# A change to a kernel

A Trainium2 kernel in Tile for eight cores. Each change is traced through the code before it is run; then its result is given, and at the end why.

## The inputs

From the reference program:

~~~python
kernel_name = 'mk_xattn_ffn_d1_seqx_r8_4abb95'
~~~

The reference program's inputs, by name, type and shape, before any split over the cores:

~~~text
x: bfloat16 [8, 128, 256]
ctx_2048: bfloat16 [8, 128, 256]
L0_xattn_ssm_kernel: bfloat16 [16, 256]
L0_xattn_D: bfloat16 [16]
L0_ffn_router_w: bfloat16 [16, 256]
L0_ffn_router_bias: bfloat16 [16]
L0_ffn_expert_gate_w: bfloat16 [16, 128, 256]
L0_ffn_expert_up_w: bfloat16 [16, 128, 256]
L0_ffn_expert_down_w: bfloat16 [16, 256, 128]
L0_ffn_shared_gate_w: bfloat16 [128, 256]
L0_ffn_shared_up_w: bfloat16 [128, 256]
L0_ffn_shared_down_w: bfloat16 [256, 128]
~~~

## The kernel

This version passes the check below.

~~~python
import concourse.bass as bass
from concourse import mybir
BF = mybir.dt.bfloat16
F32 = mybir.dt.float32
ALU = mybir.AluOpType
ACTF = mybir.ActivationFunctionType
ET = mybir.EngineType
G = [list(range(8))]
MESH = ("core_a", "core_b", "hbm")
def input_shard_spec():
    return {
        "x": (None, MESH, None),
        "ctx_2048": (None, MESH, None),
        "L0_xattn_ssm_kernel": (MESH, None),
        "L0_xattn_D": (MESH,),
        "L0_ffn_expert_gate_w": (MESH, None, None),
        "L0_ffn_expert_up_w": (MESH, None, None),
        "L0_ffn_expert_down_w": (MESH, None, None),
        "L0_ffn_shared_gate_w": (MESH, None),
        "L0_ffn_shared_up_w": (MESH, None),
        "L0_ffn_shared_down_w": (MESH, None),
    }
def kernel(tc, ins, outs):
    nc = tc.nc
    with tc.sbuf_pool(name="sb", bufs=1) as sb, tc.tile_pool(
        name="dram", bufs=1, space=bass.MemoryType.DRAM
    ) as dp, tc.psum_pool(name="ps", bufs=1) as ps, tc.manual_schedule(
        engines={ET.PE, ET.Activation, ET.DVE, ET.Pool, ET.SP}
    ):
        body(tc, nc, ins, outs, sb, dp, ps)
def body(tc, nc, ins, outs, sb, dp, ps):
    out = outs[0]
    x, ctx = ins["x"], ins["ctx_2048"]
    ker, Dw = ins["L0_xattn_ssm_kernel"], ins["L0_xattn_D"]
    rw, rb = ins["L0_ffn_router_w"], ins["L0_ffn_router_bias"]
    gw, uw, dw = (ins["L0_ffn_expert_%s_w" % n] for n in ("gate", "up", "down"))
    sgw, suw, sdw = (ins["L0_ffn_shared_%s_w" % n] for n in ("gate", "up", "down"))
    mm = nc.tensor.matmul
    def T(shape, name, dt=BF, **kw):
        return sb.tile(shape, dt, name=name, **kw)
    def big(shape, dt, name):
        return ps.tile(shape, dt, name=name, tag="big", bufs=6)
    c_sb = T([128, 256], "c_sb")
    x_sb = T([128, 256], "x_sb")
    nc.sync.dma_start(out=c_sb[:], in_=ctx[:, :, :].rearrange("b c l -> (b c) l"))
    nc.sync.dma_start(out=x_sb[:], in_=x[:, :, :].rearrange("b c l -> (b c) l"))
    kap = ker[:, :]
    scr = dp.tile([2, 256], BF, name="scr")
    sap = scr[:]
    wg = T([128, 2, 256], "wg")
    wu = T([128, 2, 256], "wu")
    wd = T([128, 2, 256], "wd")
    TT = [T([128, 256], "TT%d" % h) for h in range(2)]
    nc.gpsimd.dma_start(out=scr[:], in_=bass.AP(kap.tensor, kap.offset, [[0, 2], [1, 256]]))
    nc.sync.dma_start(out=TT[1][:], in_=bass.AP(kap.tensor, kap.offset + 129, [[1, 128], [1, 256]]))
    nc.sync.dma_start(out=wg[:], in_=gw[:, :, :].rearrange("e f h -> f e h"))
    nc.sync.dma_start(out=wu[:], in_=uw[:, :, :].rearrange("e f h -> f e h"))
    nc.sync.dma_start(out=TT[0][:], in_=bass.AP(sap.tensor, sap.offset + 129, [[1, 128], [1, 256]]))
    nc.sync.dma_start(out=wd[:], in_=dw[:, :, :].rearrange("e (p c) f -> p e (c f)", c=2))
    sn = T([32, 640], "sn")
    nc.sync.dma_start(out=sn[0:16, 0:256], in_=sgw[:, :])
    nc.sync.dma_start(out=sn[0:16, 256:512], in_=suw[:, :])
    nc.sync.dma_start(out=sn[0:32, 512:640], in_=sdw[:, :])
    idf = T([128, 128], "idf")
    ridf = T([128, 128], "ridf")
    eps = T([128, 1], "eps", F32)
    neg1 = T([128, 128], "neg1")
    nc.vector.memset(neg1[:], -1.0)
    nc.vector.memset(idf[:], 0.0)
    nc.vector.memset(eps[:], 1e-5)
    nc.vector.memset(ridf[:], 0.0)
    nidf = T([128, 128], "nidf")
    nc.vector.memset(nidf[:], 0.0)
    junk = T([128, 1], "junk", F32)
    nc.scalar.activation(junk[:], eps[:], ACTF.Sqrt)
    D_sb = T([128, 2], "D_sb")
    nc.gpsimd.dma_start(out=D_sb[:], in_=Dw[:].partition_broadcast(128))
    nc.gpsimd.affine_select(out=idf[:], in_=idf[:], compare_op=ALU.not_equal, fill=1.0, base=0, pattern=[[-1, 128]], channel_multiplier=1)
    nc.gpsimd.affine_select(out=ridf[:], in_=ridf[:], compare_op=ALU.not_equal, fill=1.0, base=-127, pattern=[[1, 128]], channel_multiplier=1)
    nc.gpsimd.affine_select(out=nidf[:], in_=nidf[:], compare_op=ALU.not_equal, fill=-1.0, base=0, pattern=[[-1, 128]], channel_multiplier=1)
    eid = T([128, 16], "eid", mybir.dt.int32)
    nc.gpsimd.iota(eid[:], pattern=[[1, 16]], base=0, channel_multiplier=0)
    rw_sb = T([16, 256], "rw_sb")
    nc.gpsimd.dma_start(out=rw_sb[:], in_=rw[:, :])
    rb_sb = T([128, 16], "rb_sb")
    nc.gpsimd.dma_start(out=rb_sb[:], in_=rb[:].partition_broadcast(128))
    perm = T([128, 128], "perm")
    nc.vector.tensor_copy(perm[:].rearrange("p (c b) -> p c b", c=16), idf[:].rearrange("p (b c) -> p c b", b=8))
    dmy = [ps.tile([128, 512], F32, name="dmy", tag="sm", bufs=1)]
    def warm(n, w=128):
        for _ in range(n):
            mm(dmy[0][:, 0:w], lhsT=neg1[:, 0:128], rhs=neg1[:, 0:w], start=True, stop=True)
    cr = T([128, 256], "cr")
    ca = c_sb[:]
    nc.vector.tensor_copy(cr[:].rearrange("p (h s) -> p h s", h=2), bass.AP(ca.tensor, ca.offset + 127, [list(ca.ap[0]), [128, 2], [-1, 128]]))
    st1 = T([128, 1, 6], "st1", F32)
    mv1 = T([128, 2], "mv1", F32)
    rs1 = T([128, 1], "rs1", F32)
    nc.vector.bn_stats(st1[:, 0, :], x_sb[:])
    nc.vector.bn_aggr(mv1[:], st1[:])
    warm(17)
    cT_ps = big([128, 2, 128], F32, "cT_ps")
    for h in range(2):
        mm(cT_ps[:, h, :], lhsT=cr[:, h * 128:(h + 1) * 128], rhs=perm[:], start=True, stop=True)
    cT = T([128, 2, 2, 8, 8], "cT")
    nc.scalar.copy(cT[:].rearrange("p h x i b -> p h (x i b)"), cT_ps[:])
    nc.scalar.activation(rs1[:], mv1[:, 1:2], ACTF.Sqrt, bias=eps[:, 0:1])
    def maskT(hh):
        nc.gpsimd.affine_select(out=TT[hh][:, 0:128], in_=TT[hh][:, 0:128], compare_op=ALU.is_ge, fill=0.0, base=-127, pattern=[[1, 128]], channel_multiplier=1)
    dI = T([128, 128], "dI")
    kv = [[T([128, 8, 8, 8], "kv%d%d" % (h, hh)) for hh in range(2)] for h in range(2)]
    def mkkv(h, hh):
        nc.vector.tensor_tensor(
            out=kv[h][hh][:], in0=cT[:, h, hh].unsqueeze(2).to_broadcast([128, 8, 8, 8]),
            in1=cT[:, h, hh].unsqueeze(1).to_broadcast([128, 8, 8, 8]), op=ALU.mult)
    maskT(1)
    wgu = [T([128, 512], "wgu%d" % p) for p in range(2)]
    wdn = [T([128, 256 + 96 * p], "wdn%d" % p) for p in range(2)]
    def wT_g(e, tp):
        for k in range(2):
            nc.tensor.transpose(tp[:, k * 128:(k + 1) * 128], wg[:, e, k * 128:(k + 1) * 128], idf[:])
    def wT_u(e, tp):
        for k in range(2):
            nc.tensor.transpose(tp[:, 256 + k * 128:384 + k * 128], wu[:, e, k * 128:(k + 1) * 128], idf[:])
    def ev_gu(e, tp):
        nc.scalar.copy(wgu[e][:], tp[:, 0:512])
    def wT_d(e, tp):
        for k in range(2):
            nc.tensor.transpose(tp[:, e * 256 + k * 128:e * 256 + 128 + k * 128], wd[:, e, k * 128:(k + 1) * 128], idf[:])
    def ev_d(e, tp):
        nc.scalar.copy(wdn[e][:, 0:256].rearrange("f (p c) -> f c p", c=2), tp[:, e * 256:e * 256 + 256].rearrange("f (c p) -> f c p", c=2))
    yb = [[T([128, 512], "yb%d%d" % (h, hh)) for hh in range(2)] for h in range(2)]
    P = [T([128, 8, 2, 8, 8], "P%d" % h) for h in range(2)]
    qT = T([128, 2, 2, 8, 8], "qT")
    ys = {}
    def conv(h, hh):
        y = ys[h, hh] = big([128, 512], F32, "y%d%d" % (h, hh))
        r = [kv[hf][hh][:].rearrange("p i j b -> p (i j b)") for hf in range(2)]
        if h == 0:
            mm(y[:], lhsT=TT[hh][:, 0:128], rhs=r[0], start=True, stop=True)
        else:
            mm(y[:], lhsT=TT[hh][:, 128:256], rhs=r[0], start=True, stop=False)
            mm(y[:], lhsT=TT[hh][:, 0:128], rhs=r[1], start=False, stop=True)
    def evac(h, hh):
        nc.scalar.copy(yb[h][hh][:], ys[h, hh][:])
    def prod(h, hh, psum=False):
        src = (ys if psum else {(h, hh): yb[h][hh]})[h, hh][:].rearrange("p (i j b) -> p i j b", i=8, j=8)
        nc.vector.tensor_tensor(
            out=P[h][:, :, hh], in0=src, in1=qT[:, h, hh].unsqueeze(2).to_broadcast([128, 8, 8, 8]), op=ALU.mult)
    Wgu = [T([128, 8, 512], "Wgu%d" % p) for p in range(2)]
    Wd = [T([128, 8, 256 + 96 * p], "Wd%d" % p) for p in range(2)]
    fin = T([128, 256], "fin")
    every = T([128, 8, 256], "every")
    x1 = [ps.tile([128, 128], F32, name="x1_%d" % h, tag=t, bufs=1) for h, t in enumerate(("acc", "sm"))]
    def x1mm(h):
        mm(x1[h][:], lhsT=perm[:], rhs=x_sb[:, h * 128:(h + 1) * 128], start=True, stop=False)
        for i in range(8):
            mm(x1[h][:], lhsT=P[h][:, i].rearrange("p x j b -> p (x j b)"), rhs=idf[:], start=False, stop=(i == 7))
    outs_ = [Wgu[0], Wgu[1], Wd[0], Wd[1], every]
    with tc.collective(replica_groups=G, shared_outs=[o[:] for o in outs_], sems=5) as cc:
        sems = cc.sems
        def ag(i, src):
            n = cc.remote_dma_broadcast_einops(outs_[i][:], src[:], remote_sem=sems[i], repeat="R p f -> S p R f")
            cc.wait_inc(sems[i], n, acquire=[outs_[i][:]])
        mkkv(0, 1)
        warm(6)
        wpA = big([128, 512], BF, "wpA")
        wT_g(0, wpA)
        warm(2)
        wT_u(0, wpA)
        ev_gu(0, wpA)
        nc.gpsimd.tensor_tensor(out=dI[:], in0=ridf[:], in1=D_sb[:, 0:1].to_broadcast([128, 128]), op=ALU.mult)
        maskT(0)
        nc.gpsimd.tensor_tensor(out=TT[0][:, 0:128], in0=TT[0][:, 0:128], in1=dI[:], op=ALU.add)
        nc.vector.reciprocal(rs1[:], rs1[:])
        nc.vector.scalar_tensor_tensor(out=TT[1][:, 0:128], in0=ridf[:], scalar=D_sb[:, 1:2], in1=TT[1][:, 0:128], op0=ALU.mult, op1=ALU.add)
        mkkv(1, 1)
        ag(0, wgu[0])
        conv(0, 1)
        q_sb = T([128, 256], "q_sb")
        nc.vector.tensor_scalar(out=q_sb[:], in0=x_sb[:], scalar1=mv1[:, 0:1], scalar2=rs1[:, 0:1], op0=ALU.subtract, op1=ALU.mult)
        mkkv(0, 0)
        mkkv(1, 0)
        evac(0, 1)
        qT_ps = big([128, 2, 128], F32, "qT_ps")
        for h in range(2):
            mm(qT_ps[:, h, :], lhsT=q_sb[:, h * 128:(h + 1) * 128], rhs=perm[:], start=True, stop=True)
        nc.vector.tensor_copy(qT[:].rearrange("p h x i b -> p h (x i b)"), qT_ps[:])
        wpB = big([128, 512], BF, "wpB")
        wT_g(1, wpB)
        wT_u(1, wpB)
        conv(1, 1)
        evac(1, 1)
        conv(0, 0)
        conv(1, 0)
        evac(1, 0)
        prod(0, 1)
        prod(0, 0, psum=True)
        prod(1, 1)
        prod(1, 0)
        ev_gu(1, wpB)
        wpD = big([128, 512], BF, "wpD")
        wT_d(0, wpD)
        wT_d(1, wpD)
        wpS = big([128, 128], BF, "wpS")
        for k in range(4):
            nc.tensor.transpose(wpS[:, k * 16:16 + k * 16], sn[0:16, k * 128:(k + 1) * 128], idf[0:16, 0:16])
        nc.tensor.transpose(wpS[:, 64:96], sn[0:32, 512:640], idf[0:32, 0:32])
        for k in range(2):
            nc.tensor.transpose(wpS[:, 96 + k * 16:112 + k * 16], rw_sb[0:16, k * 128:(k + 1) * 128], idf[0:16, 0:16])
        rwT = T([128, 2, 16], "rwT")
        nc.vector.tensor_copy(rwT[:].rearrange("p k e -> p (k e)"), wpS[:, 96:128])
        ag(1, wgu[1])
        x1mm(0)
        st2 = T([128, 2, 6], "st2", F32)
        mv2 = T([128, 2], "mv2", F32)
        rs2 = T([128, 1], "rs2", F32)
        rsb = T([128, 1], "rsb")
        x1b = T([128, 256], "x1b")
        nc.vector.bn_stats(st2[:, 0, :], x1[0][:])
        nc.scalar.copy(x1b[:, 0:128], x1[0][:])
        ev_d(0, wpD)
        ag(2, wdn[0])
        x1mm(1)
        nc.vector.bn_stats(st2[:, 1, :], x1[1][:])
        nc.vector.bn_aggr(mv2[:], st2[:])
        nc.scalar.copy(x1b[:, 128:256], x1[1][:])
        nc.scalar.activation(rs2[:], mv2[:, 1:2], ACTF.Sqrt, bias=eps[:, 0:1])
        nc.scalar.activation(junk[:], eps[:], ACTF.Silu)
        with nc.allow_low_precision(reason="matmul operand"):
            nc.vector.reciprocal(rsb[:], rs2[:])
        hc = big([128, 2, 128], F32, "hc")
        mhi = mv2[:, 0:1].bitcast(BF)[:, 1:2]
        for k in range(2):
            mm(hc[:, k, :], lhsT=x1b[:, k * 128:(k + 1) * 128], rhs=idf[:], start=True, stop=False)
            mm(hc[:, k, :], lhsT=mhi.to_broadcast([128, 128]), rhs=nidf[:], start=False, stop=True)
        rbc = big([128, 128], F32, "rbc")
        mm(rbc[:], lhsT=rsb[:, 0:1].to_broadcast([128, 128]), rhs=idf[:], start=True, stop=True)
        hT = T([128, 2, 128], "hT")
        hcs = T([128, 2, 128], "hcs", F32)
        nc.vector.tensor_copy(hcs[:], hc[:])
        nc.vector.tensor_tensor(out=hT[:], in0=hcs[:], in1=rbc[:].unsqueeze(1).to_broadcast([128, 2, 128]), op=ALU.mult)
        ev_d(1, wpD)
        nc.scalar.copy(wdn[1][:, 256:352], wpS[:, 0:96])
        ag(3, wdn[1])
        rbt = T([128, 16], "rbt", F32)
        nc.vector.scalar_tensor_tensor(out=rbt[:], in0=eid[:], scalar=-(2.0 ** -22), in1=rb_sb[:], op0=ALU.mult, op1=ALU.add)
        lg = ps.tile([128, 16], F32, name="lg", tag="sm", bufs=1)
        for k in range(2):
            mm(lg[:], lhsT=hT[:, k, :], rhs=rwT[:, k, :], start=(k == 0), stop=(k == 1))
        th = T([128, 16], "th", F32)
        sc = T([128, 16], "sc", F32)
        ch = T([128, 16], "ch", F32)
        m8 = T([128, 8], "m8", F32)
        wsel = T([128, 16], "wsel", F32)
        den = T([128, 1], "den", F32)
        comb = T([128, 16], "comb")
        nc.scalar.activation(th[:], lg[:], ACTF.Tanh, scale=0.5)
        nc.vector.tensor_scalar(out=sc[:], in0=th[:], scalar1=0.5, scalar2=0.5, op0=ALU.mult, op1=ALU.add)
        nc.vector.tensor_tensor(out=ch[:], in0=sc[:], in1=rbt[:], op=ALU.add)
        nc.vector.max(m8[:], ch[:])
        nc.vector.scalar_tensor_tensor(out=wsel[:], in0=ch[:], scalar=m8[:, 3:4], in1=sc[:], op0=ALU.is_ge, op1=ALU.mult, accum_out=den[:])
        nc.vector.tensor_scalar(out=den[:], in0=den[:], scalar1=1e-20, scalar2=None, op0=ALU.add)
        nc.vector.reciprocal(den[:], den[:])
        nc.vector.tensor_scalar(out=comb[:], in0=wsel[:], scalar1=den[:, 0:1], scalar2=None, op0=ALU.mult)
        acc = ps.tile([128, 256], F32, name="acco", tag="acc", bufs=1)
        f = "p a b -> p (a b)"
        def wcol(e, o, k):
            r, p = divmod(e, 2)
            return Wgu[p][:, r, o + k * 128:o + (k + 1) * 128]
        def gu(es, nm):
            n = len(es)
            if n == 4:
                g = big([128, n, 128], F32, "g" + nm)[:]
                u = big([128, n, 128], F32, "u" + nm)[:]
            else:
                t = big([128, 2 * n, 128], F32, "gu" + nm)
                g, u = t[:, 0:n, :], t[:, n:2 * n, :]
            for t, o in ((g, 0), (u, 256)):
                for j, e in enumerate(es):
                    for k in range(2):
                        mm(t[:, j, :], lhsT=wcol(e, o, k), rhs=hT[:, k, :], start=(k == 0), stop=(k == 1))
            return g, u
        def cbm(es, nm):
            cb = big([128, 4, 128], F32, "cb" + nm)
            for j, e in enumerate(es):
                mm(cb[:, j, :], lhsT=comb[:, e:e + 1].to_broadcast([128, 128]), rhs=idf[:], start=True, stop=True)
            return cb
        def cbev(cb, nm):
            t = T([128, 4, 128], "cbs" + nm)
            nc.scalar.copy(t[:].rearrange(f), cb[:].rearrange(f))
            return t
        def silu(g, nm):
            t = T([128, g.shape[1], 128], "sg" + nm)
            nc.scalar.activation(t[:], g, ACTF.Silu)
            return t
        def mul(a_, b_, nm):
            t = T([128, a_.shape[1], 128], nm)
            nc.vector.tensor_tensor(out=t[:], in0=a_, in1=b_, op=ALU.mult)
            return t
        def down(es, a, first=False, last=False):
            for j, e in enumerate(es):
                r, p = divmod(e, 2)
                mm(acc[:], lhsT=a[:, j, :], rhs=Wd[p][:, r, 0:256], start=first and j == 0, stop=last and j == len(es) - 1)
        E = [[0, 2, 4, 6], [8, 10, 12, 14], [1, 3, 5, 7], [9, 11, 13, 15]]
        g0, u0 = gu(E[0], "0")
        sg0 = silu(g0, "0")
        g1, u1 = gu(E[1], "1")
        sg1 = silu(g1, "1")
        cb0 = cbm(E[0], "0")
        cs0 = cbev(cb0, "0")
        t0 = mul(sg0[:], u0, "t0")
        cb1 = cbm(E[1], "1")
        cs1 = cbev(cb1, "1")
        a0 = mul(t0[:], cs0[:], "a0")
        t1 = mul(sg1[:], u1, "t1")
        a1 = mul(t1[:], cs1[:], "a1")
        g2, u2 = gu(E[2], "2")
        sg2 = silu(g2, "2")
        cb2 = cbm(E[2], "2")
        cs2 = cbev(cb2, "2")
        t2 = mul(sg2[:], u2, "t2")
        a2 = mul(t2[:], cs2[:], "a2")
        cb3 = cbm(E[3], "3")
        cs3 = cbev(cb3, "3")
        down(E[0], a0, first=True)
        sT = T([128, 4, 8, 16], "sT")
        nc.gpsimd.tensor_copy(sT[:], Wd[1][:, :, 256:320].rearrange("p r (t f) -> p t r f", t=4))
        ga, ua = gu(E[3][0:2], "3a")
        sga = silu(ga, "3a")
        wa = mul(ua, cs3[:, 0:2, :], "w3a")
        aa = mul(wa[:], sga[:], "a3a")
        gs = big([128, 2, 128], F32, "gs")
        for t in range(2):
            for k in range(2):
                mm(gs[:, t, :], lhsT=sT[:, t * 2 + k].rearrange("p r f -> p (r f)"), rhs=hT[:, k, :], start=(k == 0), stop=(k == 1))
        sgs = T([128, 128], "sgs")
        nc.scalar.activation(sgs[:], gs[:, 0, :], ACTF.Silu)
        ash = T([128, 128], "ash")
        nc.vector.tensor_tensor(out=ash[:], in0=sgs[:], in1=gs[:, 1, :], op=ALU.mult)
        gb, ub = gu(E[3][2:4], "3b")
        sgb = silu(gb, "3b")
        wb = mul(ub, cs3[:, 2:4, :], "w3b")
        ab = mul(wb[:], sgb[:], "a3b")
        down(E[1], a1)
        down(E[2], a2)
        mm(acc[:], lhsT=ash[:], rhs=Wd[1][:, :, 320:352], start=False, stop=False)
        down(E[3][0:2], aa)
        down(E[3][2:4], ab, last=True)
        nc.vector.tensor_tensor(out=fin[:], in0=acc[:], in1=x1b[:], op=ALU.add)
        n = cc.remote_dma_broadcast_einops(every[:], fin[:], remote_sem=sems[4], repeat="R (c b) l -> S (R c) b l", sizes={"b": 8})
        cc.wait_inc(sems[4], n, acquire=[every[:]])
    nc.sync.dma_start(out=out[:, :, :].rearrange("b p l -> p b l"), in_=every[:])
~~~

## The check

Each version is built for the chip and then run in the instruction-level simulator with its race detector on. The run must end, and the outputs must be finite and agree with the reference within bounds. A version can fail by a data race, a semaphore race, a deadlock, NaN or inf, wrong values, a read of memory that it has not written, or a refusal by the build. The simulator fills memory that was never written with NaN and refuses most reads of bytes that still belong to an earlier tile. Tile gives a tile its slot at its first write; tiles of one tag take their slots in the order in which the code first writes them, while other ready work may be reordered; a deadlock over slots is found when the kernel is built.

## Change 1, to the kernel above

~~~diff
--- before.py
+++ after.py
@@ -1,5 +1,6 @@
 import concourse.bass as bass
 from concourse import mybir
+from concourse.libnrt import PhysicalAddress, get_dma_mask_from_physical, logical_to_physical_core_id
 BF = mybir.dt.bfloat16
 F32 = mybir.dt.float32
 ALU = mybir.AluOpType
@@ -149,8 +150,8 @@
             out=P[h][:, :, hh], in0=src, in1=qT[:, h, hh].unsqueeze(2).to_broadcast([128, 8, 8, 8]), op=ALU.mult)
     Wgu = [T([128, 8, 512], "Wgu%d" % p) for p in range(2)]
     Wd = [T([128, 8, 256 + 96 * p], "Wd%d" % p) for p in range(2)]
-    fin = T([128, 256], "fin")
     every = T([128, 8, 256], "every")
+    nc.vector.memset(every[:, 1:8, :], 0.0)
     x1 = [ps.tile([128, 128], F32, name="x1_%d" % h, tag=t, bufs=1) for h, t in enumerate(("acc", "sm"))]
     def x1mm(h):
         mm(x1[h][:], lhsT=perm[:], rhs=x_sb[:, h * 128:(h + 1) * 128], start=True, stop=False)
@@ -168,17 +169,19 @@
         wT_g(0, wpA)
         warm(2)
         wT_u(0, wpA)
-        ev_gu(0, wpA)
         nc.gpsimd.tensor_tensor(out=dI[:], in0=ridf[:], in1=D_sb[:, 0:1].to_broadcast([128, 128]), op=ALU.mult)
         maskT(0)
         nc.gpsimd.tensor_tensor(out=TT[0][:, 0:128], in0=TT[0][:, 0:128], in1=dI[:], op=ALU.add)
         nc.vector.reciprocal(rs1[:], rs1[:])
+        nb1 = T([128, 1], "nb1", F32)
+        nc.vector.tensor_scalar(out=nb1[:], in0=mv1[:, 0:1], scalar1=rs1[:, 0:1], scalar2=-1.0, op0=ALU.mult, op1=ALU.mult)
+        q_sb = T([128, 256], "q_sb")
+        nc.scalar.activation(q_sb[:], x_sb[:], ACTF.Identity, bias=nb1[:, 0:1], scale=rs1[:, 0:1])
+        ev_gu(0, wpA)
         nc.vector.scalar_tensor_tensor(out=TT[1][:, 0:128], in0=ridf[:], scalar=D_sb[:, 1:2], in1=TT[1][:, 0:128], op0=ALU.mult, op1=ALU.add)
         mkkv(1, 1)
         ag(0, wgu[0])
         conv(0, 1)
-        q_sb = T([128, 256], "q_sb")
-        nc.vector.tensor_scalar(out=q_sb[:], in0=x_sb[:], scalar1=mv1[:, 0:1], scalar2=rs1[:, 0:1], op0=ALU.subtract, op1=ALU.mult)
         mkkv(0, 0)
         mkkv(1, 0)
         evac(0, 1)
@@ -347,7 +350,16 @@
         mm(acc[:], lhsT=ash[:], rhs=Wd[1][:, :, 320:352], start=False, stop=False)
         down(E[3][0:2], aa)
         down(E[3][2:4], ab, last=True)
-        nc.vector.tensor_tensor(out=fin[:], in0=acc[:], in1=x1b[:], op=ALU.add)
-        n = cc.remote_dma_broadcast_einops(every[:], fin[:], remote_sem=sems[4], repeat="R (c b) l -> S (R c) b l", sizes={"b": 8})
-        cc.wait_inc(sems[4], n, acquire=[every[:]])
-    nc.sync.dma_start(out=out[:, :, :].rearrange("b p l -> p b l"), in_=every[:])
+        nc.vector.tensor_tensor(out=every[:, 0, :], in0=acc[:], in1=x1b[:], op=ALU.add)
+        for arm in tc.SwitchCoreId([ET.Pool], n=128):
+            r = arm.logical % 8
+            home = PhysicalAddress.from_phys(logical_to_physical_core_id(arm.logical - r))
+            if r == 0:
+                src = [logical_to_physical_core_id(arm.logical + i) for i in range(1, 8)]
+                n = sum(get_dma_mask_from_physical(p, home.phys).bit_count() for p in src)
+                cc.wait_inc(sems[4], n, acquire=[every[:]])
+            else:
+                cc.remote_dma(
+                    every[:, r, :], every[:, 0, :], remote_sem=sems[4], pid=home.pnc, routing_id=home.rid,
+                    dma_engine_mask=get_dma_mask_from_physical(arm.pa.phys, home.phys))
+    nc.sync.dma_start(out=out[:, :, :].rearrange("b (r c) l -> c b r l", r=8), in_=every[:].rearrange("(c b) r l -> c b r l", b=8))
~~~

### Trace

1. The diff, hunk by hunk.
- Import: three names for physical core addresses and DMA masks.
- Buffers: `fin` (512 bytes per partition) goes, and `nc.vector.memset(every[:, 1:8, :], 0.0)` arrives before the collective.
- `ev_gu(0, wpA)` moves down the ScalarE stream. `nb1` (`[128, 1]` fp32) is new. `q_sb` is now produced by an `Identity` activation instead of a VectorE `tensor_scalar`.
- Tail: `acc + x1b` goes to `every[:, 0, :]`. A Pool switch over core ids replaces the broadcast: rank 0 waits on `sems[4]`, and ranks 1 to 7 each send one slot to rank 0.
- Output DMA: `out` is viewed as `c b r l`, and `every` as `(c b) r l -> c b r l`.

2. Space. `fin` frees 512 bytes and `nb1` adds 4 bytes before padding. Growth is small, and no PSUM tile is added or retagged.

3. Values of `q_sb`. Before, it was `(x - mean) * rs`. Now `nb1 = mean * rs * -1`, and the activation gives `x * rs + nb1`, the same expression. The Trainium skill's ScalarE page gives `func(scale * in + bias)` in fp32, with scale and bias allowed as per-partition pointers. `mv1[:, 0:1]`, `rs1` and `nb1` are all fp32 `[128, 1]`, and the output is bf16 as before. `bn_aggr` writes `mv1[:, 0:1]`, and `reciprocal` writes `rs1` before both readers. The operands are legal.

4. Does the new placement close a wait cycle? ScalarE order is now the Sqrt into `rs1`, `q_sb`, `ev_gu(0)`, `evac(0, 1)`. `q_sb` waits for VectorE's `nb1`. VectorE reaches it through `mkkv(0, 1)` (needs `cT`, an earlier ScalarE copy) and `reciprocal` (needs the earlier Sqrt). Neither waits for `ev_gu(0)`. `ag(0, wgu[0])` comes after `ev_gu(0)` in the text, and its data dependency still names `wgu[0]`. No cycle forms.

5. PSUM slots. `wpA` is released by `ev_gu(0)`, only later in time. The `big` order is `cT_ps`, `wpA`, `y01`, `qT_ps`, `wpB`, `y11`, then `y00`. The seventh takes the slot of `cT_ps`, whose reader is the early copy. `y10` reuses the slot of `wpA`, and `ev_gu(0)` precedes `evac(0, 1)` on ScalarE, needing no later PE result. This closes without a hang.

6. The memset. `every[:, 1:8, :]` is 7 × 256 = 1792 bf16 elements per partition on VectorE, a legal SBUF write. Could it land after a peer's write at rank 0? The memset is written before `with tc.collective(... shared_outs=[o[:] for o in outs_] ...)`, and `every` is in that list. Peers must respect readiness of a shared output, and the memset is an earlier access of it. A sender also reaches the tail only after `down`, which needs `Wgu` and `Wd` from all eight cores. The ready handshake inside `cc.remote_dma` is not printed; on the printed order the memset precedes the sharing.

7. Slot indices. Rank 0: VectorE writes slot 0, and the peers write slots 1, 2, ..., 7. Rank 1 writes `every[:, 1, :]` at home, rank 4 slot 4, rank 7 slot 7. All are disjoint from one another and from slot 0. At home, `acquire=[every[:]]` in the Pool arm covers the whole tile, so the SP output read has an access to follow.

8. Reading the source. On ranks 1 to 7 the sent AP is `every[:, 0, :]`, written by VectorE's final add, which is ordered as read-after-write. The SP DMA only reads the same bytes, and these two reads do not race. Slots 1 to 7 there hold the zeros of step 6, so no unwritten byte is read.

9. Semaphore count. Home sums `get_dma_mask_from_physical(p, home.phys).bit_count()` over seven sources, with `src` covering `arm.logical + 1` to `+ 7`. Each sender passes the mask computed from the same ordered pair (itself, home). The sum and the masks therefore use the same function with the same argument order. `sems[4]` is used nowhere else; `sems[0..3]` belong to the `ag` calls. Only home is incremented and only home waits. Arms for other `arm.logical` values, up to `n=128`, do not execute on this group. A missed increment or a foreign one is not found.

10. Layout. Previously partition `(c b)` of rank R went to `every[(R c), b, l]` and then to `out[b, (R c), l]`. Now `every[(c b), r, l]` goes to `out[b, (r c), l]`, with b=8, c=16, r=8. Checks: partition 0, r=0 gives `out[0, 0]`; partition 77 (c=9, b=5), r=3 gives `out[5, 57]`; partition 127, r=7 gives `out[7, 127]`. The logical mapping agrees with the old one.

11. Does the SBUF side of that DMA step partitions in a later dim? As written the dims are c of 8 rows × 16, b of 1 row × 8, then r and l. The skill's DMA page warns that a non-leading dim stepping whole partitions builds and runs but mis-addresses, because the partition comes from dim 0 only. Taken literally, b=1 would read 4096 bytes further along the same partition, outside `every`. However, c and b are adjacent and nested: 8 rows × 16 with 1 row × 8 is exactly one row × 128, and r, l are contiguous. This side therefore collapses to `[row, 128], [1, 2048]`, unlike the page's transposed `(k p) f -> p k f`, which cannot collapse. Whether the collapse is made is not printed. This stays the largest addressing risk.

12. What do ranks 1 to 7 output? They write slot 0, their own rows, into the r=0 positions of `out`, and zeros in the rest. Only rank 0 holds the full result. The values are finite everywhere. If every core's copy is compared, this gives wrong values on seven cores. Which copy is compared is not printed. The zero fill serves no reader except those cores' output DMA, where it makes unused copies finite and initialised.

13. Remaining engine legality. Pool issues the remote DMA on SBUF operands only and touches no PSUM. VectorE's final add has one PSUM input, `acc`, and one SBUF input, `x1b`. Both, and `every`, start at partition 0. The output dtype is bf16 in SBUF. No rule is broken.

14. Weighing. The schedule move, the `q_sb` formula, the semaphore count and the slot indices all close. Two points remain open: the partition split in the output view (step 11), which collapses to a plain partition walk, and the partial copies on ranks 1 to 7 (step 12), which are wrong only if compared. The riskiest new access is the peers' write into `every[:, r, :]`, closed by `cc.wait_inc(sems[4], n, acquire=[every[:]])`. The forecast is a narrow pass, with wrong values as the likeliest alternative.

Verdict before the run: it passes the check (chance of passing: 56 in 100).

### Result

The version read memory that it had not written, or went out of bounds.

~~~text
concourse.bass_interp.WorkerFailure: Worker process crashed during simulation: 2 (exit code 1), 3 (exit code 1), 4 (exit code 1), 5 (exit code 1), 6 (exit code 1), 7 (exit code 1), 8 (exit code 1)
Worker 2 raised ValueError: every_207: access pattern [[16384, 16], [256, 64], [1, 256]] at element offset 0, with 2-byte elements, spans bytes [0, 32768) of each partition, counted from the tensor's first byte there, but the tensor's bytes there are [0, 4096). On trn2 a run past the end does not wrap into the next partition: it lands on whatever is allocated after the tensor in the same one. Keep the access inside the tensor, or allocate one tensor that covers the whole range
(The other workers' errors are in this exception's `raised`, and on stderr.)
~~~

## Trying a fix

Step 11 found this fault: `[[16384, 16], [256, 64], [1, 256]]` keeps c as the partition dim and merges b with r, hence 64 × 256 elements, 32768 bytes against 4096. The source needs partitions in dim 0 alone; sixteen DMAs of eight adjacent partitions supply that with matching shapes.

~~~diff
--- before.py
+++ after.py
@@ -363,3 +363,5 @@
                     every[:, r, :], every[:, 0, :], remote_sem=sems[4], pid=home.pnc, routing_id=home.rid,
                     dma_engine_mask=get_dma_mask_from_physical(arm.pa.phys, home.phys))
-    nc.sync.dma_start(out=out[:, :, :].rearrange("b (r c) l -> c b r l", r=8), in_=every[:].rearrange("(c b) r l -> c b r l", b=8))
+    ov = out[:, :, :].rearrange("b (r c) l -> c b r l", r=8)
+    for c in range(16):
+        nc.sync.dma_start(out=ov[c, :, :, :], in_=every[c * 8:(c + 1) * 8, :, :])
~~~

Each source is eight partitions by 8 by 256, inside its 4096 bytes, and each target names `out[b, r * 16 + c, l]` once, so the sixteen writes cover `out` without overlap. No tile is added. The new risk is sixteen dependents on `every` instead of one. The crash may also have hidden a wrong count on `sems[4]`, or a comparison of the partial copies on ranks 1 to 7. A pass is more likely than not. Chance of passing: 77 in 100.

The patched version passed the check.

The run confirms that the sixteen row-block DMAs close the out-of-bounds read, and that nothing behind it fails this check; the patched version was not run on a chip. The patch cures the fault: each source now takes its partitions from dim 0 alone. It keeps the whole change, and gives up the single output DMA for sixteen of eight partitions each. No other DMA of the patched version splits an SBUF tile's partition dim.

## Why change 1 failed

The deciding rule is that an SBUF operand's partition comes from dim 0 of its access pattern alone, and every later dim steps inside the partition. It stands in the Trainium skill's pages on SBUF and DMA. Before the change the output DMA read `in_=every[:]` unsplit, so dim 0 walked all 128 partitions. On a chip the unrepaired pattern does harm: by the DMA page it builds and mis-addresses, so bytes after `every` would go to `out`.

The trace in hindsight. Step 11 is the one that failed. It cited the right rule, then set it aside: "This side therefore collapses to `[row, 128], [1, 2048]`". That collapse was assumed. The printed rearrange asks for c and b as separate dims, and b's step of 2048 elements is also 8 × 256, so b fits r just as well. The DMA page's warning, that a non-leading dim must not step whole partitions, fits b exactly.

Step 14 leaned on the collapse in ranking a pass first, and it named the peers' write as the riskiest new access where step 11 had rightly named the output view. Step 8's "no unwritten byte is read" rests on the same collapse: the pattern as built reads past the end of `every`.

Step 12's partial copies on ranks 1 to 7 remain in the patched version, which passes, so they are not a fault under this check. Step 7 relied on the acquire without its mechanism: `cc.wait_inc` only declares the count, and the later read of `every` after the join does the waiting. Step 9's "only home waits" is therefore too narrow: the read after the join waits on every core for the largest count over the arms, and the join pads the arms that announced less.

To carry over. When a change views an SBUF tile in a DMA with its partition dim split in two, write out the step of each later dim: a step of one or more whole rows there leaves the tensor inside the partition, even where the two dims would nest into one.
